# Two-layer graph network with edge messages, an MLP and a gated update

A Trainium2 kernel in raw Bass, and a series of changes to it. Each change is traced through the code, then its result is given.

Each edge layer runs tiles of 128 edges in steps of 24. The tensor engine forms edge products, the scalar and vector engines turn them into high and low message parts, and one-hot matmuls sum these per node window before an accumulating DMA adds the windows in DRAM. The first layer feeds an MLP of `KH` = 8 hidden and `KD` = 4 output rounds. Each of its products uses three passes over high and low halves in `F32R`. In a round the scalar engine moves three node chunks from PSUM into one of two `pre` slots, the vector engine takes the statistics, and the scalar engine applies Silu, in place for a hidden round and into `y_t` for an output round. Counting semaphores such as `mlp_mm`, `mlp_out`, `bn_ready`, `silu_done` and `s_split` order the engines, and `link` orders dependent vector instructions.

## The inputs

The reference program's inputs, by name, type and shape:

~~~text
x: float32 [1250, 512]
src: int32 [21250]
dst: int32 [21250]
edge_attr_128: float32 [21250, 128]
edge_attr_64: float32 [21250, 64]
L0_gnn_W_e: float32 [64, 512]
L0_gnn_b_e: float32 [512]
L0_gnn_W1: float32 [512, 1024]
L0_gnn_b1: float32 [1024]
L0_gnn_g1: float32 [1024]
L0_gnn_beta1: float32 [1024]
L0_gnn_W2: float32 [1024, 512]
L0_gnn_b2: float32 [512]
L0_gnn_g2: float32 [512]
L0_gnn_beta2: float32 [512]
L0_gnn_eps: float32 []
L1_gnn_W1: float32 [512, 640]
L1_gnn_b1: float32 [512]
L1_gnn_W2: float32 [512, 512]
L1_gnn_b2: float32 [512]
L1_gnn_W_ih: float32 [1536, 512]
L1_gnn_W_hh: float32 [1536, 512]
L1_gnn_b_ih: float32 [1536]
L1_gnn_b_hh: float32 [1536]
L1_gnn_gamma: float32 [512]
L1_gnn_beta: float32 [512]
L1_gnn_run_mean: float32 [512]
L1_gnn_run_var: float32 [512]
~~~

## The kernel

This version passes the check below. Parts that the changes do not touch are left out, as marked.

~~~python
from contextlib import ExitStack
import concourse.bass as bass
from concourse import mybir
F32 = mybir.dt.float32
F32R = mybir.dt.float32r
I32 = mybir.dt.int32
ALU = mybir.AluOpType
ACT = mybir.ActivationFunctionType
P = 128
N, E, D = 1250, 21250, 512
ED0, ED1 = 64, 128
H0 = 2 * D
EPS = 1e-5
KD = D // P
KH = H0 // P
GROUP = 12
TILES = -(-E // (P * 2 * GROUP)) * 2 * GROUP
GROUPS = TILES // GROUP
STEP = 2 * GROUP
STEPS = TILES // STEP
CHUNK = 4
ROWS = (-(-N // P) + 1) * P
BLOCKS = -(-N // P)
RAW, EDGE_BANKS, MSG, HOT, RING = 8, 4, 4, 3, 3
RELU_LAG, SUM_LAG = 6, 8
XB = 2
XQ = BLOCKS // XB
SB = 2
NODE_CHUNKS = [(0, 4 * P), (4 * P, 3 * P), (7 * P, N - 7 * P)]
COLS = {}
# ... lines 31 to 34 left out
NCOLS = sum(w for _, w in COLS.values())
KB = 1024
def rows_in(block):
    return min(P, N - block * P)
def blocks_of(q):
    at, w = NODE_CHUNKS[q]
    return range(at // P, -(-(at + w) // P))
def gnn_program(nc, x, src, dst, attr0, attr1, W_e, b_e, W1, W2, V1h, V1e, v_b1, V2, v_b2, Wg, cols, out):
    with ExitStack() as ctx:
# ... lines 44 to 46 left out
        def at(name, shape, dt, offset):
            return nc.alloc_sbuf_tensor_at(name, shape, dt, offset=offset)
        def sem(name):
            return ctx.enter_context(nc.semaphore(name))
        def psum(name, shape):
            return ctx.enter_context(nc.psum_tensor(name, shape, F32))
        small = [base]
        def keep(name, width, dt=F32, parts=P):
            t = at(name, [parts, width], dt, small[0])
            small[0] += -(-width * 4 // 64) * 64
            assert small[0] <= A0, name
            return t
# ... lines 59 to 84 left out
        def vec(name, k=0):
            return col[:, COLS[name][0] + k:COLS[name][0] + k + 1]
# ... lines 87 to 153 left out
        xb_dram = nc.dram_tensor("xb_dram", [BLOCKS * P, D], F32).ap()
        table_dram = nc.dram_tensor("table_dram", [N, D], F32).ap()
        sum_dram = [nc.dram_tensor("sum0_dram", [ROWS, D + 2], F32).ap(),
                    nc.dram_tensor("sum1_dram", [ROWS, D], F32).ap()]
# ... lines 158 to 207 left out
        CPS = STEP // CHUNK
        left_value = any_left[0:1, 0:1]
        STARTS = 2 + CPS + 1 - RING + 1
        LF_ALL = 16 * TILES * BLOCKS
        def wait(engine, semaphore, value):
            if not isinstance(value, int) or value > 0:
                engine.wait_ge(semaphore, value)
        def relu_on_dve(t):
            return t % 3 == 0
        def wait_gathered(engine, L, it, t):
            engine.wait_ge(gathered[L][t % RAW], it * (STEP // RAW * 16) + (t // RAW + 1) * 16)
        def feature_major(b):
            return b[:, :].rearrange("p (k n) -> p k n", k=KD)
# ... lines 221 to 223 left out
            def load_chunk(L, it, c):
                rows_of = attr_parts[L]
                wait(sp, attr_split[L], it * CPS + c - RING + 1)
                for h in range(P // rows_of):
                    sp.dma_start(attr[L][h * rows_of:(h + 1) * rows_of, c % RING, :],
                                 attr_dram[L][:, bass.ds(it * (STEP * P) + c * CHUNK * P, CHUNK * P)]
                                 ).then_inc(attr_in[L][c % RING], 16)
            def load_leftover_attr(L):
                sp.wait_ge(flag_ready, 1)
                left = sp.value_load(left_value, min_val=0, max_val=1)
                with sp.If(left > 0):
                    with sp.Fori(0, TILES) as t:
                        sp.wait_ge(lf_free[L], t + 1)
                        sp.dma_start(attr[L][0:attr_parts[L], 0, 0:P],
                                     attr_dram[L][:, bass.ds(t * P, P)]).then_inc(lf_attr_in[L], 16)
                    sp.wait_ge(lf_added[L], LF_ALL)
            def load_sums(L, stage):
                sp.wait_ge(accumulated[L], 16 * GROUPS)
                for q in range(3):
                    b = blocks_of(q)
                    sp.dma_start(stage[:, b.start:b.stop, :],
                                 sum_dram[L][b.start * P:b.stop * P, 0:D].rearrange("(t p) d -> p t d", p=P)
                                 ).then_inc(stage_in[L][q], 16)
# ... lines 247 to 324 left out
        def _(pool):
            def in_register(name, value):
                if isinstance(value, int):
                    return value
                pool.reg_mov(counts[name], pool.to_reg(value))
                return counts[name]
            counts = {name: pool.alloc_register(f"count_{name}") for name in ("one", "other")}
            def accumulate(L, g, slot, very_first):
                first_node = pool.value_load(dst_i[0:1, bass.ds((g - 1) * GROUP, 1)], min_val=0, max_val=ROWS - P)
                summed_there = in_register("one", g)
                landed = in_register("other", 16 * (g - 1))
                pool.wait_ge(start_out[L], 16 * (STARTS, ROWS // P)[L])
                pool.wait_ge(sum_out[L], summed_there)
                if not very_first:
                    pool.wait_ge(accumulated[L], landed)
                pool.dma_start(sum_dram[L][bass.ds(first_node, P), :], sums[L][:, slot, 0:width[L]],
                               accum_op=ALU.add).then_inc(accumulated[L], 16)
            def wait_table(L):
                if L == 0:
                    pool.wait_ge(xb_out, 16 * XQ)
                else:
                    for i in range(2):
                        pool.wait_ge(table_out[i], 16 * (BLOCKS // 2))
# ... lines 348 to 360 left out
            def gather_leftover(L):
                pool.wait_ge(flag_ready, 1)
                left = pool.value_load(left_value, min_val=0, max_val=1)
                with pool.If(left > 0):
                    with pool.Fori(0, TILES) as t:
# ... lines 366 to 373 left out
                        for b in range(BLOCKS):
# ... lines 375 to 379 left out
                            pool.wait_ge(lf_added[L], t * (16 * BLOCKS) + 16 * (b + 1))
            def rstd(n, slot):
                pool.wait_ge(var_ready, n)
                nc.gpsimd.tensor_tensor(moments[:, slot * 4 + 2:slot * 4 + 3], moments[:, slot * 4 + 1:slot * 4 + 2],
                                        minus_half[:, 0:1], ALU.pow).then_inc(rstd_ready, 1)
# ... lines 385 to 413 left out
        def _(pe):
            def product(acc, terms, start=True, stop=True):
                passes = [(a, b) for a_hi, a_lo, b_hi, b_lo in terms for a, b in ((a_hi, b_hi), (a_hi, b_lo), (a_lo, b_hi))]
                for i, (a, b) in enumerate(passes):
                    mm = nc.tensor.matmul(acc, a, b, start=start and i == 0,
                                          stop=stop and i == len(passes) - 1)
                return mm
            def edge_product(L, it, j):
# ... lines 422 to 430 left out
                for n, (features, W) in enumerate(passes):
                    mm = nc.tensor.matmul(acc, features[:, c % RING, ks], W[:, :], start=n == 0, stop=n == len(passes) - 1)
                mm.then_inc(edge_mm[L], 1)
            def sum_product(L, it, t):
                start, stop, half = t % GROUP == 0, t % GROUP == GROUP - 1, t // GROUP % 2
                pe.wait_ge(low[L], it * STEP + t + 1)
                pe.wait_ge(hot_ready[L], it * CPS + t // CHUNK + 1)
                if start:
                    wait(pe, sum_out[L], it * 2 + t // GROUP - 1)
                acc, h = sum_bank[half][:, :], hot[L][:, t // CHUNK % HOT, t % CHUNK, :]
                nc.tensor.matmul(acc, h, msg_hi[L][:, t % MSG, :], start=start, stop=False)
                mm = nc.tensor.matmul(acc, h, msg_lo[L][:, t % MSG, :], start=False, stop=stop)
                if L == 0:
                    mm = nc.tensor.matmul(degree_bank[half][:, 0:2], h, ones_r[:, :], start=start, stop=stop)
                mm.then_inc(summed[L], 1)
            def edges(L):
                for j in range(STEP):
                    edge_product(L, 0, j)
                    if j >= SUM_LAG:
                        sum_product(L, 0, j - SUM_LAG)
                with pe.Fori(1, STEPS) as it:
                    for j in range(STEP):
                        edge_product(L, it, j)
                        sum_product(L, it, j - SUM_LAG)
                for t in range(STEP - SUM_LAG, STEP):
                    sum_product(L, STEPS - 1, t)
            def leftover(L):
                pe.wait_ge(flag_ready, 1)
                left = pe.value_load(left_value, min_val=0, max_val=1)
                with pe.If(left > 0):
                    K, W = attr_parts[L], (We_raw, V1e_sb)[L]
# ... lines 462 to 473 left out
            def turn_sums(L, stage, blocks):
                for b in blocks:
                    for q in range(3):
                        if b == blocks_of(q).start:
                            pe.wait_ge(stage_in[L][q], 16)
                    if b >= 4:
                        pe.wait_ge(turned_low[L], b - 3)
                    for k in range(KD):
                        tr = nc.tensor.transpose(turn_bank[L][b % 4][:, k * P:(k + 1) * P], stage[:, b, k * P:(k + 1) * P],
                                                 ident[:, :])
                    tr.then_inc(turned[L], 1)
            TURN_FIRST = [range(0, 6), range(6, 9), range(9, BLOCKS)]
# ... lines 486 to 495 left out
            n = 0
            for W_hi, W_lo, X_hi, X_lo, K, M in ((W1_hi, W1_lo, h_hi, h_lo, KD, KH), (W2_hi, W2_lo, s_hi, s_lo, KH, KD)):
                def terms(m, q, chunks):
                    ms, (a, w) = slice(m * P, (m + 1) * P), NODE_CHUNKS[q]
                    return [(W_hi[:, k, ms], W_lo[:, k, ms], X_hi[:, k, a:a + w], X_lo[:, k, a:a + w]) for k in chunks]
                each = [(m, q) for m in range(M) for q in range(3)]
                early = 6 if K == KH else 0
                if early:
                    pe.wait_ge(w2_split, KH)
                    pe.wait_ge(s_split, KH - 1)
                    for i, (m, q) in enumerate(each[:early]):
                        pe.wait_ge(mlp_out, n + i - 5)
                        product(bank[2 + (n + i) % 6][:, 0:NODE_CHUNKS[q][1]], terms(m, q, range(K - 1)), stop=False)
                    pe.wait_ge(s_split, KH)
                for i, (m, q) in enumerate(each):
                    if K == KD and q == 0:
                        pe.wait_ge(w1_split, m + 1)
# ... lines 513 to 515 left out
                    if n >= 6 and i >= early:
                        pe.wait_ge(mlp_out, n - 5)
                    acc = bank[2 + n % 6][:, 0:NODE_CHUNKS[q][1]]
                    if i < early:
                        product(acc, terms(m, q, [K - 1]), start=False).then_inc(mlp_mm, 1)
                    else:
                        product(acc, terms(m, q, range(K))).then_inc(mlp_mm, 1)
                    n += 1
            pe.wait_ge(mlp_out, 3 * (KH + KD))
            for t in range(BLOCKS + 3):
                if t < BLOCKS:
# ... lines 527 to 570 left out
            for m in range(KD):
                ms = slice(m * P, (m + 1) * P)
                pe.wait_ge(v2_split, m + 1)
                for q, (a, w) in enumerate(NODE_CHUNKS):
                    if m == 0:
                        turn_sums(1, stage1, TURN_FIRST[q])
# ... lines 577 to 585 left out
            def turn_back(blocks):
                for b in blocks:
                    r = rows_in(b)
                    if b >= 8:
                        pe.wait_ge(fin_added, b - 3)
                    for k in range(KD):
                        tr = nc.tensor.transpose(last_bank[b][0:r, k * P:(k + 1) * P], bn_t[:, k, b * P:b * P + r], ident[:, :])
                    tr.then_inc(fin_turned, 1)
            n = 0
            for m in range(KD):
                pe.wait_ge(wg_split, m + 1)
                for a, w in NODE_CHUNKS:
                    def gate(source, g):
                        X_hi, X_lo = ((m_hi, m_lo), (x1_hi, x1_lo))[source]
                        return [(Wg_hi[m % 2][:, source, k, g, :], Wg_lo[m % 2][:, source, k, g, :],
                                 X_hi[:, k, a:a + w], X_lo[:, k, a:a + w]) for k in range(KD)]
                    if n >= 2:
# ... lines 603 to 630 left out
        def _(act):
            def copy(to, of):
                return nc.scalar.activation(to, of, ACT.Copy)
            def window_out(L, g, slot, first):
                act.wait_ge(summed[L], g * GROUP)
                if not first:
                    act.wait_ge(accumulated[L], 16 * (g - 2))
                if L == 0:
                    copy(sums[0][:, slot, D:D + 2], degree_bank[slot][:, 0:2])
                copy(sums[L][:, slot, 0:D], sum_bank[slot][:, :]).then_inc(sum_out[L], 1)
            def high_features(L, it, c):
                act.wait_ge(attr_in[L][c % RING], (it * (CPS // RING) + c // RING + 1) * (32, 16)[L])
                wait(act, edge_mm[L], it * STEP + (c - RING + 1) * CHUNK)
                copy((attr_hl, attr_hi)[L][:, c % RING, :], attr[L][:, c % RING, :]).then_inc(attr_high[L], 1)
            def message_high(L, it, t):
                if relu_on_dve(t):
                    return
                wait_gathered(act, L, it, t)
                wait(act, summed[L], it * STEP + t - MSG + 1)
                nc.scalar.activation(msg_hi[L][:, t % MSG, :], raw[L][:, t % RAW, :], ACT.Relu).then_inc(relued_act[L], 1)
            def edge_step(L, it, first):
                for j in range(STEP):
                    if j % CHUNK == 0:
                        high_features(L, it, j // CHUNK + 1)
                    act.wait_ge(edge_mm[L], it * STEP + j + 1)
                    wait(act, low[L], it * STEP + j - RAW + 1)
                    copy(raw[L][:, j % RAW, :], e_bank[j % EDGE_BANKS][:, :]).then_inc(edge_out[L], 1)
                    if not first or j >= RELU_LAG:
                        message_high(L, it, j - RELU_LAG)
                    if j % GROUP == SUM_LAG and (not first or j > GROUP):
                        window_out(L, it * 2 + j // GROUP, 1 - j // GROUP, first)
            def edges(L):
                high_features(L, 0, 0)
                edge_step(L, 0, True)
                with act.Fori(1, STEPS) as it:
                    edge_step(L, it, False)
                for t in range(STEP - RELU_LAG, STEP):
                    message_high(L, STEPS - 1, t)
                window_out(L, GROUPS, 1, False)
                act.wait_ge(flag_ready, 1)
                left = act.value_load(left_value, min_val=0, max_val=1)
                with act.If(left > 0):
                    act.wait_ge(lf_added[L], LF_ALL)
            def high_of_turned(L, hi):
                for b in range(BLOCKS):
                    r = rows_in(b)
                    act.wait_ge(turned[L], b + 1)
                    copy(hi[:, :, b * P:b * P + r], feature_major(turn_bank[L][b % 4])[:, :, 0:r]).then_inc(turned_high[L], 1)
            edges(0)
            high_of_turned(0, h_hi)
            def silu(c):
                act.wait_ge(bn_ready, c + 1)
                to = pre[:, c % 2, :] if c < KH else y_t[:, c - KH, :]
                at4 = 4 * (c % 2)
                for a, w in NODE_CHUNKS if c == KH + KD - 1 else [(0, N)]:
                    nc.scalar.activation(to[:, a:a + w], pre[:, c % 2, a:a + w], ACT.Silu, scale=moments[:, at4 + 2:at4 + 3],
                                         bias=moments[:, at4 + 3:at4 + 4]).then_inc(silu_done, 1)
            n = 0
            for c in range(KH + KD):
                if c == KH:
                    silu(c - 1)
                for q, (a, w) in enumerate(NODE_CHUNKS):
                    act.wait_ge(mlp_mm, n + 1)
                    if c >= 2 and q == 0:
                        act.wait_ge(s_split, min(c - 1, KH))
                        act.wait_ge(silu_done, c - 1)
                    nc.scalar.activation(pre[:, c % 2, a:a + w], bank[2 + n % 6][:, 0:w], ACT.Identity,
                                         bias=vec("b1", c) if c < KH else vec("b2", c - KH)).then_inc(mlp_out, 1)
                    n += 1
                    if q == 0 and c not in (0, KH):
                        silu(c - 1)
            silu(KH + KD - 1)
            for b in range(BLOCKS):
                r = rows_in(b)
                act.wait_ge(x1_turned, b + 1)
                copy(x1_hi[:, :, b * P:b * P + r], feature_major(bank[2 + b % 2])[:, :, 0:r]).then_inc(x1_high, 1)
# ... lines 707 to 713 left out
            for m in range(KD):
                for a, w in NODE_CHUNKS:
                    act.wait_ge(m_mm, n + 1)
                    copy(m_hi[:, m, a:a + w], bank[4 + n % 4][:, 0:w]).then_inc(m_high, 1)
                    n += 1
            act.wait_ge(gate_bias_ready, 1)
            def last_norm(blocks):
                for b in blocks:
                    r, at4 = rows_in(b), 4 * (b % 2)
                    act.wait_ge(fin_bias, b + 1)
                    if b >= 2:
                        act.wait_ge(fin_out[b % 2], 16 * (b // 2))
                    nc.scalar.activation(fin[0:r, b % 2, :], last[0:r, b % 2, :], ACT.Identity,
                                         scale=moments[0:r, at4 + 2:at4 + 3],
                                         bias=moments[0:r, at4 + 3:at4 + 4]).then_inc(fin_ready, 1)
            n = 0
            for m in range(KD):
                for a, w in NODE_CHUNKS:
                    four = bank[4 * (n % 2):4 * (n % 2) + 4]
                    act.wait_ge(gate_mm, 4 * n + 2)
                    if n >= 2:
                        act.wait_ge(gru_done, n - 1)
                    nc.scalar.activation(g_r[:, n % 2, 0:w], four[0][:, 0:w], ACT.Sigmoid,
                                         bias=gate_bias[:, m:m + 1]).then_inc(r_done, 1)
                    if n >= 3 * KD - 2:
                        last_norm(blocks_of(n % 3 - 1))
# ... lines 740 to 742 left out
                    nc.scalar.activation(g_n[:, 0:w], g_r[:, n % 2, 0:w], ACT.Tanh,
                                         bias=vec("b_ih", 2 * KD + m)).then_inc(n_done, 1)
                    act.wait_ge(gate_mm, 4 * n + 4)
                    nc.scalar.activation(g_z[:, n % 2, 0:w], four[3][:, 0:w], ACT.Sigmoid,
                                         bias=gate_bias[:, KD + m:KD + m + 1]).then_inc(z_done, 1)
                    n += 1
            last_norm(blocks_of(2))
        @block.vector
        def _(dve):
            steps = [0]
            def link(ins):
                steps[0] += 1
                ins.then_inc(dve_step, 1)
                dve.wait_ge(dve_step, steps[0])
            def low_part(to, value, high):
                return nc.vector.tensor_tensor(to, value, high.bitcast(F32), ALU.subtract)
            def split(hi, lo, raw):
                link(nc.vector.tensor_copy(hi, raw))
                return low_part(lo, raw, hi)
            def count_left():
                link(nc.vector.tensor_scalar(dst_left[:, :], in_window[:, :], 0.0, None, ALU.is_lt))
                link(nc.vector.scalar_tensor_tensor(dst_left[:, :], in_window[:, :], float(P - 1), dst_left[:, :],
                                                    ALU.is_gt, ALU.add))
                link(nc.vector.scalar_tensor_tensor(dst_left[:, :], dst_f[:, :], 0.0, dst_left[:, :], ALU.is_ge, ALU.mult))
                link(nc.vector.tensor_reduce(left_n[:, 0:1], dst_left[:, :], mybir.AxisListType.X, ALU.add))
                link(nc.vector.scalar_tensor_tensor(dst_left[:, :], dst_f[:, :], 1.0, dst_left[:, :], ALU.add, ALU.mult))
                link(nc.vector.tensor_scalar(dst_left[:, :], dst_left[:, :], -1.0, None, ALU.add))
                nc.vector.nop().then_inc(left_ready, 1)
                dve.wait_ge(left_counted, 1)
                nc.vector.tensor_scalar(any_left[0:1, :], misc[0:1, 16:17], 0.0, None, ALU.is_gt).then_inc(flag_ready, 1)
            dve.wait_ge(cols_in, 16)
            nc.vector.tensor_scalar(one_eps[:, :], vec("eps"), 1.0, None, ALU.add).then_inc(eps_ready, 1)
            dve.wait_ge(be_in, 16)
            for q in range(XQ):
# ... lines 777 to 783 left out
            dve.wait_ge(we_in, 32)
            split(We_hi[:, :], We_lo[:, :], We_raw[:, :]).then_inc(we_split, 1)
            dve.wait_ge(pool_consts, 4)
            nc.vector.tensor_copy(iota_f[:, :], iota_i[:, :])
            nc.vector.tensor_copy(ones_r[:, :], ones[:, 0:2])
            dve.wait_ge(base_ready, 1)
            link(nc.vector.tensor_copy(base_sb[:, :], misc[:, 0:GROUPS]))
            by_group = [t[:, :].rearrange("p (g i) -> p g i", i=GROUP) for t in (in_window, dst_f)]
            link(nc.vector.tensor_tensor(*by_group, base_sb[:, :].unsqueeze(2).broadcast_to([P, GROUPS, GROUP]), ALU.subtract))
            nc.vector.nop().then_inc(window_ready, 1)
            nc.vector.memset(zero_rows[:, :], 0.0).then_inc(zero_ready, 1)
            dve.wait_ge(eps_ready, 1)
            dve.wait_ge(xb_ready, XQ)
            count_left()
            nc.vector.tensor_scalar(x_in[:, :, :], x_in[:, :, :], one_eps[:, 0:1], None, ALU.mult).then_inc(start_ready, 1)
            def low_features(L, it, c):
                dve.wait_ge(attr_high[L], it * CPS + c + 1)
                s = c % RING
                if L == 0:
                    i = low_part(attr_hl[ED0:P, s, :], attr[0][ED0:P, s, :], attr_hl[ED0:P, s, :])
                else:
                    i = low_part(attr_lo[:, s, :], attr[1][:, s, :], attr_hi[:, s, :])
                i.then_inc(attr_split[L], 1)
            def one_hots(L, it, c):
                wait(dve, summed[L], it * STEP + (c - HOT + 1) * CHUNK)
                nodes = iota_f[:, :].unsqueeze(1).broadcast_to([P, CHUNK, P])
                own = in_window[:, bass.ds(it * STEP + c * CHUNK, CHUNK)].unsqueeze(2).broadcast_to([P, CHUNK, P])
                nc.vector.tensor_tensor(hot[L][:, c % HOT, :, :], nodes, own, ALU.is_equal).then_inc(hot_ready[L], 1)
            def message_parts(L, it, t):
                wait_gathered(dve, L, it, t)
                wait(dve, summed[L], it * STEP + t - MSG + 1)
                if relu_on_dve(t):
                    nc.vector.tensor_scalar(msg_hi[L][:, t % MSG, :], raw[L][:, t % RAW, :], 0.0, None,
                                            ALU.max).then_inc(relued_dve[L], 1)
                    dve.wait_ge(relued_dve[L], it * (STEP // 3) + t // 3 + 1)
                else:
                    dve.wait_ge(relued_act[L], it * (STEP - STEP // 3) + t - t // 3)
                nc.vector.scalar_tensor_tensor(msg_lo[L][:, t % MSG, :], raw[L][:, t % RAW, :], 0.0,
                                               msg_hi[L][:, t % MSG, :].bitcast(F32), ALU.max,
                                               ALU.subtract).then_inc(low[L], 1)
            def split_w1(m):
                ms = slice(m * P, (m + 1) * P)
                split(W1_hi[:, :, ms], W1_lo[:, :, ms], W1_raw[:, :, ms]).then_inc(w1_split, 1)
            def split_w2(k):
                split(W2_hi[:, k, :], W2_lo[:, k, :], W2_raw[:, k, :]).then_inc(w2_split, 1)
            def split_v2(m):
                ms = slice(m * P, (m + 1) * P)
                split(V2_hi[:, :, ms], V2_lo[:, :, ms], V2_raw[:, :, ms]).then_inc(v2_split, 1)
            def indices(L, it, group):
                first_tile = it * STEP + group * GROUP
                half = group % 2 * GROUP
                nc.vector.tensor_copy(idx_now[:, half:half + GROUP],
                                      src_sb[:, bass.ds(first_tile, GROUP)]).then_inc(idx_copied[L], 1)
            def edge_step(L, it, first):
                for j in range(STEP):
                    c = j // CHUNK
                    if j % CHUNK == 0:
                        low_features(L, it, c + 1)
                    if not first or j >= RELU_LAG:
                        message_parts(L, it, j - RELU_LAG)
                    if j % GROUP == RELU_LAG:
                        indices(L, it, j // GROUP + 1)
                    if j % CHUNK == 2:
                        one_hots(L, it, c)
            def edges(L):
                indices(L, 0, 0)
                low_features(L, 0, 0)
                edge_step(L, 0, True)
                with dve.Fori(1, STEPS) as it:
                    edge_step(L, it, False)
                for t in range(STEP - RELU_LAG, STEP):
                    message_parts(L, STEPS - 1, t)
                leftover(L)
            def leftover(L):
                dve.wait_ge(flag_ready, 1)
                left = dve.value_load(left_value, min_val=0, max_val=1)
                with dve.If(left > 0):
                    dve.wait_ge(accumulated[L], 16 * GROUPS)
                    nc.vector.nop().then_inc(lf_free[L], 1)
                    with dve.Fori(0, TILES) as t:
# ... lines 864 to 868 left out
                        dve.wait_ge(lf_msg_steps[L], t * 3 + 2)
                        nc.vector.tensor_scalar(lf_msg[L][:, :], lf_msg[L][:, :], 0.0, None,
                                                ALU.max).then_inc(lf_msg_steps[L], 1)
                        dve.wait_ge(lf_msg_steps[L], t * 3 + 3)
                        for b in range(BLOCKS):
                            nc.vector.tensor_scalar(lf_hot[L][:, :], iota_f[:, :], float(b * P), lf_dst[:, 0:1], ALU.add,
                                                    ALU.is_equal).then_inc(lf_hot_ready[L], 1)
                            dve.wait_ge(lf_summed[L], t * BLOCKS + b + 1)
                            if b:
                                dve.wait_ge(lf_added[L], t * (16 * BLOCKS) + 16 * b)
                            if L == 0:
                                nc.vector.tensor_copy(sums[0][:, 0, D:D + 2], misc[:, 0:2])
                            nc.vector.tensor_copy(sums[L][:, 0, 0:D], sum_bank[0][:, :]).then_inc(lf_copied[L], 1)
                        dve.wait_ge(lf_added[L], t * (16 * BLOCKS) + 16 * BLOCKS)
                        nc.vector.nop().then_inc(lf_free[L], 1)
            def low_of_turned(L, hi, lo):
                for b in range(BLOCKS):
                    r = rows_in(b)
                    dve.wait_ge(turned_high[L], b + 1)
                    low_part(lo[:, :, b * P:b * P + r], feature_major(turn_bank[L][b % 4])[:, :, 0:r],
                             hi[:, :, b * P:b * P + r]).then_inc(turned_low[L], 1)
            def variance(slot, parts, value, before=None):
                n = len(value)
                for q, v in enumerate(value):
                    if before:
                        before(q)
                    i = nc.vector.bn_stats(stats[0:parts, slot * 18 + q * 6:slot * 18 + q * 6 + 6], v)
                link(i)
                link(nc.vector.bn_aggr(moments[0:parts, slot * 4:slot * 4 + 2], stats[0:parts, slot * 18:slot * 18 + 6 * n]))
                at4 = slot * 4 + 1
                nc.vector.tensor_scalar(moments[0:parts, at4:at4 + 1], moments[0:parts, at4:at4 + 1], EPS, None,
                                        ALU.add).then_inc(var_ready, 1)
            edges(0)
            dve.wait_ge(w1_in, 32)
            for m in range(KH // 2):
                split_w1(m)
            low_of_turned(0, h_hi, h_lo)
            rstds = [0]
            def rstd_now():
                rstds[0] += 1
                dve.wait_ge(rstd_ready, rstds[0])
            def split_hidden(c):
                dve.wait_ge(silu_done, c + 1)
                split(s_hi[:, c, :], s_lo[:, c, :], pre[:, c % 2, :]).then_inc(s_split, 1)
            for c in range(KH + KD):
                variance(c % 2, P, [pre[:, c % 2, a:a + w] for a, w in NODE_CHUNKS],
                         lambda q: dve.wait_ge(mlp_out, 3 * c + q + 1))
                if c < 2:
                    split_w1(KH // 2 + 2 * c)
                elif c < 6:
                    if c == 2:
                        dve.wait_ge(w2_in, 16)
                    split_w2(2 * c - 4)
                rstd_now()
                at4 = 4 * (c % 2)
                g, beta = (vec("g1", c), vec("beta1", c)) if c < KH else (vec("g2", c - KH), vec("beta2", c - KH))
                link(nc.vector.tensor_tensor(moments[:, at4 + 2:at4 + 3], moments[:, at4 + 2:at4 + 3], g, ALU.mult))
                link(nc.vector.tensor_tensor(moments[:, at4 + 3:at4 + 4], moments[:, at4:at4 + 1], moments[:, at4 + 2:at4 + 3],
                                             ALU.mult))
                nc.vector.tensor_tensor(moments[:, at4 + 3:at4 + 4], beta, moments[:, at4 + 3:at4 + 4],
                                        ALU.subtract).then_inc(bn_ready, 1)
                if c < KH:
                    if c < 2:
                        split_w1(KH // 2 + 2 * c + 1)
                    elif c < 6:
                        split_w2(2 * c - 3)
                    split_hidden(c)
                if c == KH:
                    dve.wait_ge(v1h_in, 16)
                    split(V1h_hi[:, :, :], V1h_lo[:, :, :], V1h_raw[:, :, :]).then_inc(v1h_split, 1)
            def normalize(to, parts, slot):
                rstd_now()
                return nc.vector.tensor_scalar(to, lnx[0:parts, slot, :], moments[0:parts, slot * 4:slot * 4 + 1],
                                               moments[0:parts, slot * 4 + 2:slot * 4 + 3], ALU.subtract, ALU.mult)
            dve.wait_ge(rows_in_done, 16)
            dve.wait_ge(vb1_in, 16)
            for t in range(BLOCKS + 3):
                if t < BLOCKS:
                    r = rows_in(t)
                    dve.wait_ge(back_turned, t + 1)
                    if t == 1:
                        dve.wait_ge(silu_done, KH + KD + 2)
                    if t >= 2:
                        dve.wait_ge(x1_ready, t - 1)
                    i = nc.vector.tensor_tensor(lnx[0:r, t % 2, :], bank[t % 2][0:r, :], rows[0:r, t, :], ALU.add)
                    i.then_inc(back_added, 1)
                    dve.wait_ge(back_added, t + 1)
                    variance(t % 2, r, [lnx[0:r, t % 2, :]])
                b = t - 1
                if 0 <= b < BLOCKS:
                    r = rows_in(b)
                    normalize(rows[0:r, b, :], r, b % 2).then_inc(x1_ready, 1)
                b = t - 2
                if 0 <= b < BLOCKS:
                    r = rows_in(b)
                    dve.wait_ge(x1_high, b + 1)
                    low_part(x1_lo[:, :, b * P:b * P + r], feature_major(bank[2 + b % 2])[:, :, 0:r],
                             x1_hi[:, :, b * P:b * P + r]).then_inc(x1_low, 1)
                b = t - 3
                if b >= 0:
                    r = rows_in(b)
                    dve.wait_ge(table_mm, b + 1)
                    if b >= 2:
                        dve.wait_ge(table_out[b % 2], 16 * (b // 2))
                    nc.vector.tensor_tensor(table_sb[0:r, b % 2, :], bank[4 + b % 2][0:r, :], vb1_bc[0:r, :],
                                            ALU.add).then_inc(table_ready, 1)
            dve.wait_ge(v1e_in, 16)
            split(V1e_hi[:, :], V1e_lo[:, :], V1e_sb[:, :]).then_inc(v1e_split, 1)
            edges(1)
            dve.wait_ge(v2_in, 16)
            for m in range(KD):
                split_v2(m)
            dve.wait_ge(vb2_in, 16)
            split(v_b2_hi[:, :], v_b2_lo[:, :], v_b2_raw[:, :]).then_inc(vb2_split, 1)
            low_of_turned(1, r_hi, r_lo)
            def split_gates(m):
                dve.wait_ge(wg_in, 16 * (m + 1))
                flat = (t[:, :, :, :, :].rearrange("p a k g n -> p (a k g n)") for t in (Wg_hi[m % 2], Wg_lo[m % 2]))
                split(*flat, Wg_raw[:, :]).then_inc(wg_split, 1)
            n = 0
            for m in range(KD):
                for a, w in NODE_CHUNKS:
                    dve.wait_ge(m_high, n + 1)
                    low_part(m_lo[:, m, a:a + w], bank[4 + n % 4][:, 0:w], m_hi[:, m, a:a + w]).then_inc(m_low, 1)
                    n += 1
                    if n == 6:
# ... lines 995 to 998 left out
            at_var = COLS["run_var"][0]
            nc.vector.tensor_scalar(bn_scale[:, :], col[:, at_var:at_var + KD], EPS, None, ALU.add).then_inc(var_ready, 1)
            rstd_now()
            a = {name: COLS[name][0] for name in ("gamma", "beta", "run_mean")}
            link(nc.vector.tensor_tensor(bn_scale[:, :], bn_scale[:, :], col[:, a["gamma"]:a["gamma"] + KD], ALU.mult))
            link(nc.vector.tensor_tensor(bn_bias[:, :], bn_scale[:, :], col[:, a["run_mean"]:a["run_mean"] + KD], ALU.mult))
            link(nc.vector.tensor_tensor(bn_bias[:, :], col[:, a["beta"]:a["beta"] + KD], bn_bias[:, :], ALU.subtract))
            def last_blocks(blocks):
                def last_bias(b):
                    r, at4 = rows_in(b), 4 * (b % 2)
                    rstd_now()
                    nc.vector.scalar_tensor_tensor(moments[0:r, at4 + 3:at4 + 4], moments[0:r, at4:at4 + 1], -1.0,
                                                   moments[0:r, at4 + 2:at4 + 3], ALU.mult, ALU.mult).then_inc(fin_bias, 1)
                for b in blocks:
                    r = rows_in(b)
                    dve.wait_ge(fin_turned, b + 1)
                    if b >= 2:
                        dve.wait_ge(fin_ready, b - 1)
                    nc.vector.scalar_tensor_tensor(last[0:r, b % 2, :], rows[0:r, b, :], 2.0, last_bank[b][0:r, :], ALU.mult,
                                                   ALU.add).then_inc(fin_added, 1)
                    dve.wait_ge(fin_added, b + 1)
                    variance(b % 2, r, [last[0:r, b % 2, :]])
                    if b > blocks.start:
                        last_bias(b - 1)
                last_bias(blocks.stop - 1)
            n = 0
            for m in range(KD):
                for q, (a, w) in enumerate(NODE_CHUNKS):
                    if n >= 3 * KD - 2:
                        last_blocks(blocks_of(q - 1))
                    four = bank[4 * (n % 2):4 * (n % 2) + 4]
                    gr, gz, gn, gd = g_r[:, n % 2, 0:w], g_z[:, n % 2, 0:w], g_n[:, 0:w], g_d[:, 0:w]
                    dve.wait_ge(r_done, n + 1)
                    dve.wait_ge(gate_mm, 4 * n + 3)
                    link(nc.vector.scalar_tensor_tensor(gr, four[1][:, 0:w], vec("b_hh", 2 * KD + m), gr, ALU.add, ALU.mult))
                    nc.vector.tensor_tensor(gr, gr, four[2][:, 0:w], ALU.add).then_inc(n_in, 1)
                    dve.wait_ge(n_done, n + 1)
                    link(nc.vector.tensor_tensor(gd, x1_hi[:, m, a:a + w].bitcast(F32), gn, ALU.subtract))
                    link(nc.vector.tensor_tensor(gd, gd, x1_lo[:, m, a:a + w].bitcast(F32), ALU.add))
                    dve.wait_ge(z_done, n + 1)
                    link(nc.vector.tensor_tensor(gd, gd, gz, ALU.mult))
                    link(nc.vector.tensor_tensor(gd, gd, gn, ALU.add))
                    nc.vector.tensor_scalar(bn_t[:, m, a:a + w], gd, bn_scale[:, m:m + 1], bn_bias[:, m:m + 1],
                                            ALU.mult, ALU.add).then_inc(gru_done, 1)
# ... lines 1043 to 1046 left out
def kernel(**inputs):
# ... lines 1048 to 1051 left out
    def by_tile(index, fill, tiles=TILES):
        full = np.full(tiles * P, fill, index.dtype)
        full[:E] = index
        return full.reshape(tiles, P).T
    def turned(attr):
        full = np.zeros((attr.shape[1], (TILES + CHUNK) * P), attr.dtype)
        full[:, :E] = attr.T
        return full
    x = np.zeros((BLOCKS * P, D), a["x"].dtype)
    x[:N] = a["x"]
# ... lines 1062 to 1086 left out
    args = [nc.dram_tensor(k, v.shape, mybir.dt.from_np(v.dtype), kind="ExternalInput").ap() for k, v in arrays.items()]
    args.append(nc.dram_tensor("out", (N, D), F32, kind="ExternalOutput").ap())
    gnn_program(nc, *args)
    r = run_bass_kernel_spmd(nc, [arrays], core_ids=[0])
    return r.results[0]["out"]
~~~

## The check

Each version is built for the chip and then run in the instruction-level simulator with its race detector on. The run must end, and the outputs must be finite and agree with the reference within bounds. A version can fail by a data race (a PSUM bank conflict among them), a semaphore race, a deadlock, NaN or inf, wrong values, a read of memory that it has not written, or a refusal by the build. The simulator fills memory that was never written with NaN and refuses most reads of bytes that still belong to an earlier tile.

## Change 1, to the kernel above

~~~diff
--- before.py
+++ after.py
@@ -682,6 +682,9 @@
                 act.wait_ge(bn_ready, c + 1)
                 to = pre[:, c % 2, :] if c < KH else y_t[:, c - KH, :]
                 at4 = 4 * (c % 2)
+                if c < KH:
+                    nc.scalar.activation(s_hi[:, c, :], pre[:, c % 2, :], ACT.Silu, scale=moments[:, at4 + 2:at4 + 3],
+                                         bias=moments[:, at4 + 3:at4 + 4])
                 for a, w in NODE_CHUNKS if c == KH + KD - 1 else [(0, N)]:
                     nc.scalar.activation(to[:, a:a + w], pre[:, c % 2, a:a + w], ACT.Silu, scale=moments[:, at4 + 2:at4 + 3],
                                          bias=moments[:, at4 + 3:at4 + 4]).then_inc(silu_done, 1)
@@ -821,6 +824,7 @@
                 nc.vector.scalar_tensor_tensor(msg_lo[L][:, t % MSG, :], raw[L][:, t % RAW, :], 0.0,
                                                msg_hi[L][:, t % MSG, :].bitcast(F32), ALU.max,
                                                ALU.subtract).then_inc(low[L], 1)
+            W1_FIRST = KH - 2
             def split_w1(m):
                 ms = slice(m * P, (m + 1) * P)
                 split(W1_hi[:, :, ms], W1_lo[:, :, ms], W1_raw[:, :, ms]).then_inc(w1_split, 1)
@@ -900,7 +904,7 @@
                                         ALU.add).then_inc(var_ready, 1)
             edges(0)
             dve.wait_ge(w1_in, 32)
-            for m in range(KH // 2):
+            for m in range(W1_FIRST):
                 split_w1(m)
             low_of_turned(0, h_hi, h_lo)
             rstds = [0]
@@ -909,16 +913,16 @@
                 dve.wait_ge(rstd_ready, rstds[0])
             def split_hidden(c):
                 dve.wait_ge(silu_done, c + 1)
-                split(s_hi[:, c, :], s_lo[:, c, :], pre[:, c % 2, :]).then_inc(s_split, 1)
+                low_part(s_lo[:, c, :], pre[:, c % 2, :], s_hi[:, c, :]).then_inc(s_split, 1)
             for c in range(KH + KD):
                 variance(c % 2, P, [pre[:, c % 2, a:a + w] for a, w in NODE_CHUNKS],
                          lambda q: dve.wait_ge(mlp_out, 3 * c + q + 1))
-                if c < 2:
-                    split_w1(KH // 2 + 2 * c)
-                elif c < 6:
-                    if c == 2:
+                if c == 0:
+                    split_w1(W1_FIRST)
+                elif c < 5:
+                    if c == 1:
                         dve.wait_ge(w2_in, 16)
-                    split_w2(2 * c - 4)
+                    split_w2(2 * c - 2)
                 rstd_now()
                 at4 = 4 * (c % 2)
                 g, beta = (vec("g1", c), vec("beta1", c)) if c < KH else (vec("g2", c - KH), vec("beta2", c - KH))
@@ -928,11 +932,14 @@
                 nc.vector.tensor_tensor(moments[:, at4 + 3:at4 + 4], beta, moments[:, at4 + 3:at4 + 4],
                                         ALU.subtract).then_inc(bn_ready, 1)
                 if c < KH:
-                    if c < 2:
-                        split_w1(KH // 2 + 2 * c + 1)
-                    elif c < 6:
-                        split_w2(2 * c - 3)
-                    split_hidden(c)
+                    if c == 0:
+                        split_w1(W1_FIRST + 1)
+                    elif c < 5:
+                        split_w2(2 * c - 1)
+                    if c:
+                        split_hidden(c - 1)
+                    if c == KH - 1:
+                        split_hidden(c)
                 if c == KH:
                     dve.wait_ge(v1h_in, 16)
                     split(V1h_hi[:, :, :], V1h_lo[:, :, :], V1h_raw[:, :, :]).then_inc(v1h_split, 1)
~~~

The change has the scalar engine write `s_hi` with a second Silu, leaves only the subtraction in `split_hidden`, defers that call by one round, and re-divides the `W1` and `W2` splits. Two things are to be checked: whether `silu_done` covers the write of `s_hi[:, c, :]` that `split_hidden` reads, and whether every `s_split` wait before a `pre` slot is rewritten can be met without a cycle.

For `c < KH`, `silu(c)` now queues two activations. The first reads `pre[:, c % 2, :]` and writes `s_hi[:, c, :]`. The second reads the same slot with the same scale and bias, overwrites it, and carries the increment of `silu_done`. The Trainium skill's PSUM page states that the scalar engine's queue is strict FIFO and that an attached increment fires on completion, so count `c + 1` stands behind both writes. `split_hidden(c)` waits for that count and finds both operands.

Scalar round `c`, for `c` from 2 to 8, rewrites slot `c % 2` once `s_split` is `c - 1`, after `split_hidden(c - 2)`. That call sits in vector round `c - 1` and needs `silu(c - 2)`, issued in scalar round `c - 1` after chunk 0, on a `bn_ready` from vector round `c - 2`. None of this needs scalar round `c`.

In vector round 7 the extra `split_hidden(7)` needs `silu(7)`, issued at `c == KH` before the waits of round 8. `W1` blocks 0 to 7 and `W2` blocks 0 to 7 are each split once, in order.

Verdict: it passes the check.

Result: the version passed the check.

## Change 2, on top of change 1

~~~diff
--- before.py
+++ after.py
@@ -891,13 +891,10 @@
                     dve.wait_ge(turned_high[L], b + 1)
                     low_part(lo[:, :, b * P:b * P + r], feature_major(turn_bank[L][b % 4])[:, :, 0:r],
                              hi[:, :, b * P:b * P + r]).then_inc(turned_low[L], 1)
-            def variance(slot, parts, value, before=None):
-                n = len(value)
-                for q, v in enumerate(value):
-                    if before:
-                        before(q)
-                    i = nc.vector.bn_stats(stats[0:parts, slot * 18 + q * 6:slot * 18 + q * 6 + 6], v)
-                link(i)
+            def add_stats(slot, parts, q, value):
+                at = slot * 18 + q * 6
+                return nc.vector.bn_stats(stats[0:parts, at:at + 6], value)
+            def variance(slot, parts, n):
                 link(nc.vector.bn_aggr(moments[0:parts, slot * 4:slot * 4 + 2], stats[0:parts, slot * 18:slot * 18 + 6 * n]))
                 at4 = slot * 4 + 1
                 nc.vector.tensor_scalar(moments[0:parts, at4:at4 + 1], moments[0:parts, at4:at4 + 1], EPS, None,
@@ -911,12 +908,19 @@
             def rstd_now():
                 rstds[0] += 1
                 dve.wait_ge(rstd_ready, rstds[0])
+            def node_stats(c, q):
+                a, w = NODE_CHUNKS[q]
+                dve.wait_ge(mlp_out, 3 * c + q + 1)
+                return add_stats(c % 2, P, q, pre[:, c % 2, a:a + w])
             def split_hidden(c):
                 dve.wait_ge(silu_done, c + 1)
-                low_part(s_lo[:, c, :], pre[:, c % 2, :], s_hi[:, c, :]).then_inc(s_split, 1)
+                split(s_hi[:, c, :], s_lo[:, c, :], pre[:, c % 2, :]).then_inc(s_split, 1)
             for c in range(KH + KD):
-                variance(c % 2, P, [pre[:, c % 2, a:a + w] for a, w in NODE_CHUNKS],
-                         lambda q: dve.wait_ge(mlp_out, 3 * c + q + 1))
+                for q in range(3):
+                    if q or not 0 < c < KH:
+                        i = node_stats(c, q)
+                link(i)
+                variance(c % 2, P, 3)
                 if c == 0:
                     split_w1(W1_FIRST)
                 elif c < 5:
@@ -936,10 +940,9 @@
                         split_w1(W1_FIRST + 1)
                     elif c < 5:
                         split_w2(2 * c - 1)
-                    if c:
-                        split_hidden(c - 1)
-                    if c == KH - 1:
-                        split_hidden(c)
+                    if c < KH - 1:
+                        node_stats(c + 1, 0)
+                    split_hidden(c)
                 if c == KH:
                     dve.wait_ge(v1h_in, 16)
                     split(V1h_hi[:, :, :], V1h_lo[:, :, :], V1h_raw[:, :, :]).then_inc(v1h_split, 1)
@@ -960,7 +963,8 @@
                     i = nc.vector.tensor_tensor(lnx[0:r, t % 2, :], bank[t % 2][0:r, :], rows[0:r, t, :], ALU.add)
                     i.then_inc(back_added, 1)
                     dve.wait_ge(back_added, t + 1)
-                    variance(t % 2, r, [lnx[0:r, t % 2, :]])
+                    link(add_stats(t % 2, r, 0, lnx[0:r, t % 2, :]))
+                    variance(t % 2, r, 1)
                 b = t - 1
                 if 0 <= b < BLOCKS:
                     r = rows_in(b)
@@ -1024,7 +1028,8 @@
                     nc.vector.scalar_tensor_tensor(last[0:r, b % 2, :], rows[0:r, b, :], 2.0, last_bank[b][0:r, :], ALU.mult,
                                                    ALU.add).then_inc(fin_added, 1)
                     dve.wait_ge(fin_added, b + 1)
-                    variance(b % 2, r, [last[0:r, b % 2, :]])
+                    link(add_stats(b % 2, r, 0, last[0:r, b % 2, :]))
+                    variance(b % 2, r, 1)
                     if b > blocks.start:
                         last_bias(b - 1)
                 last_bias(blocks.stop - 1)
~~~

The change takes `bn_stats` out of `variance`, runs `node_stats(c + 1, 0)` ahead of `split_hidden(c)`, and has `split_hidden` write `s_hi` again in the same round. Two things are to be checked: whether the `mlp_out` wait in `node_stats(c + 1, 0)` can be met before `split_hidden(c)` has run, and whether the scalar and vector writes of `s_hi[:, c, :]` are ordered by `silu_done`.

In vector round `c`, `node_stats(c + 1, 0)` waits for `mlp_out` at `3c + 4`, which is chunk 0 of scalar round `c + 1`. For `c` above 0, that chunk asks for `s_split` at `c`, given by `split_hidden(c - 1)` one vector round earlier, and for `silu_done` at `c`, given by `silu(c - 1)` in scalar round `c`. Its product asks for `w1_split` at `c + 2`, and all eight splits are queued before the first early call. `split_hidden(c)` is not needed. It then waits for `silu(c)`, which follows chunk 0 on the scalar queue and whose `bn_ready` precedes `node_stats`.

The early statistics go to slot `(c + 1) % 2`, last read by the linked `bn_aggr` of round `c - 1`. Rounds 1 to 7 skip `q` = 0, so each chunk is counted once.

The scalar write of `s_hi[:, c, :]` precedes, on a queue that is strict FIFO per the Trainium skill's PSUM page, the activation that increments `silu_done`. `split` writes the same bytes only after waiting for `c + 1`, and the matmuls wait for `s_split`, raised after `low_part`.

Verdict: it passes the check.

Result: the version passed the check.

## Change 3, to the kernel above

~~~diff
--- before.py
+++ after.py
@@ -909,7 +909,7 @@
                 dve.wait_ge(rstd_ready, rstds[0])
             def split_hidden(c):
                 dve.wait_ge(silu_done, c + 1)
-                split(s_hi[:, c, :], s_lo[:, c, :], pre[:, c % 2, :]).then_inc(s_split, 1)
+                low_part(s_lo[:, c, :], pre[:, c % 2, :], s_hi[:, c, :]).then_inc(s_split, 1)
             for c in range(KH + KD):
                 variance(c % 2, P, [pre[:, c % 2, a:a + w] for a, w in NODE_CHUNKS],
                          lambda q: dve.wait_ge(mlp_out, 3 * c + q + 1))
~~~

The change replaces the `split` call in `split_hidden` with a `low_part` call that subtracts `s_hi[:, c, :]` from `pre` and still increments `s_split`. Two things are to be checked: whether the reuse of a `pre` slot still waits for its last read through `s_split`, and whether `s_hi[:, c, :]` holds the high part of `pre` before `low_part` and the matmuls read it.

Scalar round `c` refills slot `c % 2` of `pre` after `act.wait_ge(s_split, min(c - 1, KH))`. For `c` from 2 to 9, count `c - 1` comes from `split_hidden(c - 2)`, the last reader of that slot. The increment still sits on the `low_part` instruction that reads `pre[:, c % 2, :]`, and there is still one per call, 8 in all. The reuse of the slots stays ordered.

`split(hi, lo, raw)` is two instructions: a linked `tensor_copy(hi, raw)` and then `low_part(lo, raw, hi)`. The first of them was the write of `s_hi[:, c, :]`. The new line keeps only the second, which takes `s_hi[:, c, :]` as its third argument, an input. The wait in front of it is for `silu_done` at `c + 1`, and `silu(c)` writes `to`, which for `c < KH` is `pre[:, c % 2, :]`. That count says nothing about `s_hi`.

The first call, `split_hidden(0)` in vector round 0, therefore reads `s_hi[:, 0, :]` with the high part never placed there. The matmuls come later, since they wait for `s_split` at 7, so the subtraction is the first illegal read. On a chip `s_hi` would keep whatever its bytes held before, and `s_lo` would be the difference from that.

Verdict: it reads memory that it has not written, or goes out of bounds.

Result: the version read memory that it had not written, or went out of bounds.

~~~text
RuntimeError: Attempt to read data for sbuf tensor s_hi_114 (id: 71) accessed memory that's potentially conflicting with
  - stage0_113 (line 48, 
~~~
